# A change to a kernel

A Trainium2 kernel in raw Bass. Each change is traced through the code before it is run; then its result is given, and at the end why.

## The inputs

From the reference program:

~~~python
kernel_name = 'mk_decoder_postln_d1_seqx_r4_000eb5'
~~~

The reference program's inputs, by name, type and shape:

~~~text
x: float32 [1, 2048, 256]
ctx_1024: float32 [1, 1601, 256]
L0_attn_Wq: float32 [256, 512]
L0_attn_Wk: float32 [256, 512]
L0_attn_Wv: float32 [256, 512]
L0_attn_Wo: float32 [512, 256]
L0_attn_bo: float32 [256]
L0_xattn_Wq: float32 [256, 256]
L0_xattn_bq: float32 [256]
L0_xattn_Wk: float32 [256, 256]
L0_xattn_bk: float32 [256]
L0_xattn_Wv: float32 [256, 256]
L0_xattn_bv: float32 [256]
L0_xattn_Wo: float32 [256, 256]
L0_xattn_bo: float32 [256]
L0_ffn_gate_w: float32 [16, 256]
L0_ffn_w1: float32 [16, 128, 256]
L0_ffn_w3: float32 [16, 128, 256]
L0_ffn_w2: float32 [16, 256, 128]
L0_ffn_sw1: float32 [128, 256]
L0_ffn_sw3: float32 [128, 256]
L0_ffn_sw2: float32 [256, 128]
~~~

## The kernel

This version passes the check below. Parts that the changes do not touch are left out, as marked.

~~~python
from contextlib import ExitStack
import concourse.bass as bass
from concourse import mybir
F32 = mybir.dt.float32
BF16 = mybir.dt.bfloat16
F32R = mybir.dt.float32r
ALU = mybir.AluOpType
ACT = mybir.ActivationFunctionType
X = mybir.AxisListType.X
P = 128
SEQ, DIM = 2048, 256
KEYS = 1601
TILES = SEQ // P
CHUNK = 512
CHUNKS = SEQ // CHUNK
TPC = CHUNK // P
DK = DIM // P
S_HEADS, S_DH = 8, 64
S_HID = S_HEADS * S_DH
SF = S_HID // P
S_SCALE = S_DH ** -0.5
C_HEADS, C_DH = 16, 16
C_SCALE = C_DH ** -0.5
GROUP = 4
GROUPS = C_HEADS // GROUP
KT = -(-KEYS // P)
LASTK = KEYS - (KT - 1) * P
VW = P // GROUP
SPLIT = 6
LEVELS = 3
SROWS = SPLIT * C_DH
Q_LEVEL = (0, 0, 0, 1, 1, 2)
K_LEVEL = (0, 1, 2, 0, 1, 0)
PIECES = 4
PW = -(-KEYS // PIECES)
UNITS = TPC * GROUP * PIECES
SPLIT_STEPS = 6
LEAD = KT + 4
EXPERTS, HID, TOPK = 16, 128, 4
FFN = EXPERTS + 1
EW = 2 * DK * HID + DIM
W_SLOTS = 4
AHEAD = 3
GATE_FIRST = (CHUNKS - 1) * TPC
EPS = 1e-5
R3 = -(-(5 * 1024 + DK * KEYS + 3 * DK * DIM) // 8) * 8
def krows(kt):
    return P if kt < KT - 1 else LASTK
def buffer(G):
    return (G + 1) % GROUPS
def piece(n):
    at = 0 if n == 0 else PW + (n - 1) * (PW - 1)
    return at, PW if n == 0 else PW - 1
assert sum(piece(n)[1] for n in range(PIECES)) == KEYS and LASTK > 0
def decoder_layer(nc, a, out):
    with ExitStack() as ctx:
        def sb(name, shape, dt=F32):
            return ctx.enter_context(nc.sbuf_tensor(name, shape, dt))
        def sem(name):
            return ctx.enter_context(nc.semaphore(name))
        kparts_d = nc.dram_tensor("kparts_d", (LEVELS, DIM, KEYS), BF16).ap()
        qparts_d = nc.dram_tensor("qparts_d", (LEVELS, DIM, SEQ), BF16).ap()
        psum = ctx.enter_context(nc.psum_tensor("psum", [P, 8 * CHUNK], F32))
        def bank(n, w=1):
            return psum[:, n * CHUNK:(n + w) * CHUNK]
        MAX_BANKS = (3, 6, 7)
        ST_BANKS = 3
        x_sb = sb("x_sb", [P, TILES, DIM])
        numT = sb("numT", [P, CHUNK])
        attn = sb("attn", [P, TPC, GROUPS, GROUP, C_DH])
        attnT = sb("attnT", [P, DK, CHUNK])
        wo_c = sb("wo_c", [P, DK, DIM])
        den_rec = sb("den_rec", [P, TPC, GROUP, 1])
        ident = sb("ident", [P, P])
        ident_b = sb("ident_b", [P, P], BF16)
        half_neg = sb("half_neg", [P, TPC])
        stats = sb("stats", [P, TPC, 6])
        meanvar = sb("meanvar", [P, TPC, 2])
        var_eps = sb("var_eps", [P, TPC])
        rstd = sb("rstd", [P, TPC])
        bq_c = sb("bq_c", [P, DK])
        bk_c = sb("bk_c", [P, DK])
        small = sb("small", [P, 64])
        mpart = sb("mpart", [P, 2, TPC * GROUP, PIECES])
        negmax = sb("negmax", [P, TPC * GROUP])
        nres = sb("nres", [P, TPC * GROUP])
        mlev = sb("mlev", [P, TPC, LEVELS, GROUP], BF16)
        maxT = sb("maxT", [LEVELS * GROUP, 2, CHUNK], BF16)
        bo_row = sb("bo_row", [P, DIM])
        bv_row = sb("bv_row", [P, DIM])
        boc_row = sb("boc_row", [P, DIM])
        nkmax = sb("nkmax", [P, SF])
        ksum = sb("ksum", [P, SF])
        krec = sb("krec", [P, SF])
        gate_wT = sb("gate_wT", [P, DK, EXPERTS])
        logits, probs, zero_gate, gate_work, gate_equal, gate_count = (
            sb(name, [P, TILES, EXPERTS]) for name in
            ("logits", "probs", "zero_gate", "gate_work", "gate_equal", "gate_count"))
        top8 = sb("top8", [P, TILES, 8])
        gate_parts = sb("gate_parts", [P, TILES, 2, EXPERTS], F32R)
        sel_f = sb("sel_f", [P, EXPERTS])
        expert_sel = sb("expert_sel", [P, EXPERTS], F32R)
        tanh_h = sb("tanh_h", [P, 2, CHUNK])
        weighted = sb("weighted", [P, CHUNK])
        ffnT = attnT
        in_attention = ExitStack()
        def early(name, shape):
            return in_attention.enter_context(nc.sbuf_tensor(name, shape, F32))
        xT = early("xT", [P, DK, SEQ])
        region3 = early("region3", [P, R3])
        region1 = early("region1", [P, C_HEADS * (KEYS + 1) // 2 + KT * C_HEADS * VW])
        ekT = region1[:, 0:SF * SEQ].rearrange("p (f n) -> p f n", f=SF)
        v_s = region1[:, SF * SEQ:2 * SF * SEQ].rearrange("p (t n) -> p t n", t=TILES)
        KW = C_HEADS * KEYS // 2
        kstack = region1[:, 0:KW].bitcast(BF16).rearrange("p (h n) -> p h n", h=C_HEADS)
        vals = region1[:, KW:KW + KT * C_HEADS * VW].rearrange("p (t h w) -> p t h w", t=KT, h=C_HEADS)
        region2 = early("region2", [P, 4 * CHUNK // 2 * GROUP + 3 * GROUP * CHUNK])
        def r2(at, n):
            return region2[:, at:at + n]
        ek = r2(0, TILES * CHUNK).rearrange("p (t n) -> p t n", t=TILES)
        context = r2(TILES * CHUNK, SF * P).rearrange("p (f n) -> p f n", f=SF)
        kf = r2(0, DK * KEYS).rearrange("p (f n) -> p f n", f=DK)
        kres = r2(DK * KEYS, KEYS)
        kpart = r2(3 * KEYS + 1, 3 * KEYS + 3).bitcast(BF16)[:, 0:DK * LEVELS * KEYS].rearrange(
            "p (k f n) -> p k f n", k=LEVELS, f=DK)
        qexp = r2(0, 2 * S_HID).rearrange("p (b n) -> p b n", b=2)
        qnorm = r2(1024, 2 * S_HID).rearrange("p (b n) -> p b n", b=2)
        qsT = r2(2048, 2 * S_HID).rearrange("p (b n) -> p b n", b=2)
        resid = r2(3072, 2 * DIM).rearrange("p (b n) -> p b n", b=2)
        qf = r2(3584, DK * CHUNK)
        qres = r2(4608, DK * CHUNK)
        qpart = r2(5632, LEVELS * DK * CHUNK // 2).bitcast(BF16).rearrange("p (k n) -> p k n", k=LEVELS)
        qstack = r2(3 * GROUP * CHUNK, 4 * GROUP * CHUNK // 2).bitcast(BF16).rearrange("p (b h n) -> p b h n", b=4, h=GROUP)
        prob = r2(0, 3 * GROUP * CHUNK).rearrange("p (b h n) -> p b h n", b=3, h=GROUP)
        def r3(at, n, **k):
            return region3[:, at:at + n]
        wq_s, wk_s, wv_s = (r3(1024 * n, 1024).rearrange("p (k n) -> p k n", k=DK) for n in range(3))
        wo_s = r3(3072, 1024).rearrange("p (f n) -> p f n", f=SF)
        fold = r3(4096, 1024).rearrange("p (f n) -> p f n", f=SF)
        ctxT = r3(5120, DK * KEYS).rearrange("p (k n) -> p k n", k=DK)
        wq_c, wk_c, wv_c = (r3(5120 + DK * KEYS + 512 * n, 512).rearrange("p (k n) -> p k n", k=DK)
                            for n in range(3))
        in_attention.close()
        x2_hi = sb("x2_hi", [P, DK, SEQ], F32R)
        x2_lo = sb("x2_lo", [P, DK, SEQ], F32R)
        comb = sb("comb", [P, SEQ], F32R)
        w_raw = sb("w_raw", [P, W_SLOTS, EW])
        blend_s = sb("blend_s", [P, CHUNK])
        sb("rest_of_region3", [P, R3 - DK * SEQ - SEQ - W_SLOTS * EW - CHUNK])
        w_hi = sb("w_hi", [P, FFN, EW], F32R)
        w_lo = sb("w_lo", [P, FFN, EW], F32R)
        act_hi = sb("act_hi", [P, 2, CHUNK], F32R)
        act_lo = sb("act_lo", [P, 2, CHUNK], F32R)
        act_h = sb("act_h", [P, 2, CHUNK])
        silu_h = sb("silu_h", [P, CHUNK])
        def sems(*names):
            return [sem(n) for n in names]
        ld_xT, ld_wk, ld_wv, ld_wq, ld_wo, ld_x, ld_ctx, ld_cw, ld_bias, ld_woc = sems(
            "ld_xT", "ld_wk", "ld_wv", "ld_wq", "ld_wo", "ld_x", "ld_ctx", "ld_cw", "ld_bias", "ld_woc")
        (consts_ready, zeros_ready, x_biased, kT_ready, kmax_ready, k_exp, v_ready, v_copied, ekT_ready,
         ek_copied, ctx_ready, ctx_copied, fold_ready, fold_copied) = sems(
            "consts_ready", "zeros_ready", "x_biased", "kT_ready", "kmax_ready", "k_exp", "v_ready",
            "v_copied", "ekT_ready", "ek_copied", "ctx_ready", "ctx_copied", "fold_ready", "fold_copied")
        kc_ready, kc_copied, k_split, k_written, k_stacked, vc_ready, vc_copied = sems(
            "kc_ready", "kc_copied", "k_split", "k_written", "k_stacked", "vc_ready", "vc_copied")
        (q_ready, q_centred, q_exp, qn_ready, qT_ready, qT_copied, y_ready, y_read, b_var, b_rstd,
         x1_ready, x1T_ready, x1T_copied, qp_ready, qf_copied, q_split, q_written) = sems(
            "q_ready", "q_centred", "q_exp", "qn_ready", "qT_ready", "qT_copied", "y_ready", "y_read",
            "b_var", "b_rstd", "x1_ready", "x1T_ready", "x1T_copied", "qp_ready", "qf_copied", "q_split",
            "q_written")
        q_stacked = sems(*(f"q_stacked{g}" for g in range(GROUPS)))
        (max_scores, max_read, max_split, maxT_ready, maxT_copied, max_stacked, st_ready, p_ready,
         pv_done, num_copied, den_ready, attn_ready, co_ready, co_read, c_var, c_rstd, x2_ready, x2T_ready,
         x2T_copied) = sems(
            "max_scores", "max_read", "max_split", "maxT_ready", "maxT_copied", "max_stacked",
            "st_ready", "p_ready", "pv_done", "num_copied", "den_ready", "attn_ready", "co_ready", "co_read",
            "c_var", "c_rstd", "x2_ready", "x2T_ready", "x2T_copied")
        gate_centred, gate_exp, zero_ready = sems("gate_centred", "gate_exp", "zero_ready")
        ld_w = sems(*(f"ld_w{n}" for n in range(W_SLOTS)))
        w_hi_ready, w_lo_ready, x2_hi_ready, x2_lo_ready, logits_copied, comb_copied, gate_turned, gate_ready = sems(
            "w_hi_ready", "w_lo_ready", "x2_hi_ready", "x2_lo_ready", "logits_copied", "comb_copied",
            "gate_turned", "gate_ready")
        blend_ready, blend_copied, weighted_ready, act_ready, act_hi_ready, act_lo_ready = sems(
            "blend_ready", "blend_copied", "weighted_ready", "act_ready", "act_hi_ready", "act_lo_ready")
        sel_ready, x1_biased, attnT_ready, attnT_copied = sems("sel_ready", "x1_biased", "attnT_ready", "attnT_copied")
        (logits_ready, h_ready, tanh_ready, h_read,
         act_done, ffn_copied, ffnN_ready, ffnN_read, d_var, d_rstd, out_ready, out_written) = sems(
            "logits_ready", "h_ready", "tanh_ready",
            "h_read", "act_done", "ffn_copied", "ffnN_ready", "ffnN_read",
            "d_var", "d_rstd", "out_ready", "out_written")
        vec_step = sem("vec_step")
        pool_step = sem("pool_step")
        block = ctx.enter_context(nc.Block())
        def units_until(step):
            return min(CHUNKS * GROUPS * UNITS, -(-UNITS * (step + 1 + LEAD) // KT))
        STEPS = CHUNKS * GROUPS * KT
        @block.sync
        def _(sp):
            sp.dma_start(xT[:, :, :], a["xT"].rearrange("(k p) n -> p k n", p=P)).then_inc(ld_xT, 16)
            sp.dma_start(wv_s, a["L0_attn_Wv"].rearrange("(k p) n -> p k n", p=P)).then_inc(ld_wv, 16)
            sp.dma_start(ctxT, a["ctxT"].rearrange("(k p) n -> p k n", p=P)).then_inc(ld_ctx, 16)
            sp.dma_start(wq_s, a["L0_attn_Wq"].rearrange("(k p) n -> p k n", p=P)).then_inc(ld_wq, 16)
            for w, name in ((wq_c, "L0_xattn_Wq"), (wk_c, "L0_xattn_Wk"), (wv_c, "L0_xattn_Wv")):
                sp.dma_start(w, a[name].rearrange("(k p) n -> p k n", p=P)).then_inc(ld_cw, 16)
            sp.dma_start(wo_c[:, :, :], a["L0_xattn_Wo"].rearrange("(k p) n -> p k n", p=P)).then_inc(ld_woc, 16)
            sp.wait_ge(k_split, 1)
            for k in range(LEVELS):
                sp.dma_start(kparts_d[k].rearrange("(f p) n -> p f n", p=P), kpart[:, k]).then_inc(k_written, 16)
            sp.wait_ge(k_written, 16 * LEVELS)
            for b in range(SPLIT):
                sp.dma_start(kstack[C_DH * b:C_DH * b + C_DH, :, :],
                             kparts_d[K_LEVEL[b]].rearrange("(h d) n -> d h n", d=C_DH)).then_inc(k_stacked, 16)
            def load_weights(e):
                slot = e % W_SLOTS
                if e >= W_SLOTS:
                    sp.wait_ge(w_lo_ready, e - W_SLOTS + 1)
                for n, name in enumerate(("w1T", "w3T")):
                    src = a[name][:, e, :] if e < EXPERTS else a["s" + name]
                    sp.dma_start(w_raw[:, slot, n * DK * HID:(n + 1) * DK * HID].rearrange("p (k n) -> p k n", k=DK),
                                 src.rearrange("(k p) n -> p k n", p=P)).then_inc(ld_w[slot], 16)
                sp.dma_start(w_raw[:, slot, 2 * DK * HID:EW],
                             a["w2T"][:, e, :] if e < EXPERTS else a["sw2T"]).then_inc(ld_w[slot], 16)
            def stack_queries(G):
                c, g = divmod(G, GROUPS)
                if G == GROUPS - 1:
                    sp.wait_ge(q_written, 16 * CHUNKS)
                if G >= 4:
                    sp.wait_ge(st_ready, GROUP * KT * (G - 3))
                for b in range(SPLIT):
                    sp.dma_start(
                        qstack[C_DH * b:C_DH * b + C_DH, buffer(G), :, :],
                        qparts_d[Q_LEVEL[b], g * GROUP * C_DH:(g + 1) * GROUP * C_DH,
                                 c * CHUNK:(c + 1) * CHUNK].rearrange("(h d) n -> d h n", d=C_DH)
                    ).then_inc(q_stacked[g], 16)
            def stack_max(G):
                sp.wait_ge(maxT_copied, G + 1)
                for k in range(LEVELS):
                    sp.dma_start(qstack[SROWS + k:SROWS + k + 1, buffer(G), :, :],
                                 maxT[GROUP * k:GROUP * k + GROUP, G % 2, :]).then_inc(max_stacked, 16)
# ... lines 240 to 248 left out
            for G in range(n + 2):
# ... lines 250 to 253 left out
                if G == 2:
                    sp.wait_ge(vc_ready, KT)
                    for e in range(W_SLOTS):
                        load_weights(e)
# ... lines 258 to 266 left out
            def link(ins):
                n[0] += 1
                ins.then_inc(pool_step, 1)
                pool.wait_ge(pool_step, n[0])
# ... lines 271 to 292 left out
            def inverse_deviation(var, done, t, w):
                pool.wait_ge(var, t + 1)
                at = t % TPC if w == 1 else 0
                pool.tensor_tensor(rstd[:, at:at + w], var_eps[:, at:at + w], half_neg[:, 0:w],
                                   ALU.pow).then_inc(done, 1)
            def second_part_x2(c, k):
                pool.wait_ge(x2_hi_ready, DK * c + k + 1)
                part = (slice(None), k, slice(c * CHUNK, (c + 1) * CHUNK))
                pool.tensor_tensor(x2_lo[part], attnT[:, k, :], x2_hi[part].bitcast(F32),
                                   ALU.subtract).then_inc(x2_lo_ready, 1)
            def second_part_w(e):
                pool.wait_ge(w_hi_ready, e + 1)
                pool.tensor_tensor(w_lo[:, e, :], w_raw[:, e % W_SLOTS, :], w_hi[:, e, :].bitcast(F32),
                                   ALU.subtract).then_inc(w_lo_ready, 1)
# ... lines 307 to 324 left out
        def _(act):
# ... lines 326 to 371 left out
            def copy_max(G):
                act.wait_ge(maxT_ready, G + 1)
                if G >= 2:
                    act.wait_ge(max_stacked, 16 * LEVELS * (G - 1))
                act.activation(maxT[:, G % 2, :], bank(5).bitcast(BF16)[0:LEVELS * GROUP, 0:CHUNK],
                               ACT.Copy).then_inc(maxT_copied, 1)
            def copy_num(G):
                act.wait_ge(pv_done, KT * (G + 1))
                if G >= 1:
                    act.wait_ge(den_ready, G)
                act.activation(numT[:, :], bank(4), ACT.Copy).then_inc(num_copied, 1)
            def copy_attnT(c, k):
                act.wait_ge(attnT_ready, DK * c + k + 1)
                if c >= 1:
                    act.wait_ge(logits_ready, c)
                    act.wait_ge(x2_lo_ready, DK * c)
                act.activation(attnT[:, k, :], bank(5), ACT.Copy).then_inc(attnT_copied, 1)
            def copy_x2T(c, k):
                act.wait_ge(x2T_ready, DK * c + k + 1)
                if k == 0:
                    act.wait_ge(co_ready, 2 * (c + 1))
                act.activation(attnT[:, k, :], bank(5), ACT.Copy).then_inc(x2T_copied, 1)
                act.wait_ge(x2T_copied, DK * c + k + 1)
                act.activation(x2_hi[:, k, c * CHUNK:(c + 1) * CHUNK], attnT[:, k, :], ACT.Copy).then_inc(x2_hi_ready, 1)
            def copy_logits(c):
                act.wait_ge(logits_ready, c + 1)
                act.activation(logits[:, TPC * c:TPC * (c + 1), :].rearrange("p t e -> p (t e)"),
                               bank(5)[:, 0:TPC * EXPERTS], ACT.Copy).then_inc(logits_copied, 1)
            def exp_gate(call, lo, hi):
                act.wait_ge(gate_centred, call)
                act.activation(gate_work[:, lo:hi, :], gate_work[:, lo:hi, :], ACT.Exp).then_inc(gate_exp, 1)
            def first_part_w(e):
                act.wait_ge(ld_w[e % W_SLOTS], 16 * 3 * (e // W_SLOTS + 1))
                act.activation(w_hi[:, e, :], w_raw[:, e % W_SLOTS, :], ACT.Copy).then_inc(w_hi_ready, 1)
            copy_max(0)
            act.wait_ge(q_written, 16 * CHUNKS)
            for G in range(CHUNKS * GROUPS):
                c, g = divmod(G, GROUPS)
                for kt in range(KT):
                    s = KT * G + kt
                    r = krows(kt)
                    if s >= 3:
# ... lines 414 to 439 left out
            def copy_ffn(c):
                act.wait_ge(act_done, FFN * (c + 1))
                if c == 0:
                    act.wait_ge(logits_ready, CHUNKS)
                    act.wait_ge(x2_lo_ready, DK * CHUNKS)
                else:
                    act.wait_ge(ffnN_ready, 2 * c)
                for d in range(DK):
                    act.activation(ffnT[:, d, :], bank(6 + d), ACT.Copy).then_inc(ffn_copied, 1)
# ... lines 449 to 482 left out
        def _(pe):
# ... lines 484 to 502 left out
                                       start=(k == 0), stop=(k == DK - 1))
                    mm.then_inc(v_ready, 1)
                if t >= 1:
                    u = t - 1
                    pe.wait_ge(k_exp, 4)
                    if u >= 2:
                        pe.wait_ge(ek_copied, u - 1)
                    for f in range(SF):
                        mm = pe.transpose(bank(4 + u % 2)[:, f * P:(f + 1) * P], ekT[:, f, u * P:(u + 1) * P],
                                          ident[:, :])
                    mm.then_inc(ekT_ready, 1)
            pe.wait_ge(v_copied, TILES)
            pe.wait_ge(ek_copied, TILES)
            for f in range(SF):
                for t in range(TILES):
                    mm = pe.matmul(bank(6)[:, f * P:(f + 1) * P], v_s[:, t, f * P:(f + 1) * P],
                                   ek[:, t, f * P:(f + 1) * P], start=(t == 0), stop=(t == TILES - 1))
            mm.then_inc(ctx_ready, 1)
            pe.wait_ge(ld_ctx, 16)
            pe.wait_ge(ld_cw, 16 * 3)
            for f in range(DK):
                if f == 1:
                    pe.wait_ge(fold_copied, 1)
                for n in range(0, KEYS, CHUNK):
                    w = min(CHUNK, KEYS - n)
                    for k in range(DK):
                        mm = pe.matmul(bank(4 * f + n // CHUNK)[:, 0:w], wk_c[:, k, f * P:(f + 1) * P],
                                       ctxT[:, k, n:n + w], start=(k == 0), stop=(k == DK - 1))
                mm.then_inc(kc_ready, 1)
                if f == 0:
                    pe.wait_ge(ctx_copied, 2)
                    pe.wait_ge(ld_wo, 16)
                    for j in range(SF):
                        mm = pe.matmul(bank(4 + j // 2)[:, (j % 2) * DIM:(j % 2 + 1) * DIM], context[:, j, :],
                                       wo_s[:, j, :], start=True, stop=True)
                    mm.then_inc(fold_ready, 1)
            pe.wait_ge(ld_wq, 16)
            pe.wait_ge(kc_copied, 2)
            for i in range(TILES + 13):
                if i < TILES:
                    if i >= 2:
                        pe.wait_ge(q_centred, i - 1)
                    for k in range(DK):
                        mm = pe.matmul(bank(i % 2), xT[:, k, i * P:(i + 1) * P], wq_s[:, k, :],
                                       start=(k == 0), stop=(k == DK - 1))
                    mm.then_inc(q_ready, 1)
                t = i - 2
                if 0 <= t < TILES:
                    pe.wait_ge(qn_ready, t + 1)
                    if t >= 2:
                        pe.wait_ge(qT_copied, t - 1)
                    for f in range(SF):
                        mm = pe.transpose(bank(2 + t % 2)[:, f * P:(f + 1) * P],
                                          qnorm[:, t % 2, f * P:(f + 1) * P], ident[:, :])
                    mm.then_inc(qT_ready, 1)
                t = i - 3
                if 0 <= t < TILES:
                    pe.wait_ge(qT_copied, t + 1)
                    if t >= 1:
                        pe.wait_ge(y_read, t)
                    for f in range(SF):
                        mm = pe.matmul(bank(4)[:, 0:DIM], qsT[:, t % 2, f * P:(f + 1) * P], fold[:, f, :],
                                       start=(f == 0), stop=(f == SF - 1))
                    mm.then_inc(y_ready, 1)
                t = i - 6
                if 0 <= t < TILES:
                    pe.wait_ge(x1_ready, t + 1)
                    if t >= 1:
                        pe.wait_ge(x1T_copied, t)
                    for k in range(DK):
                        mm = pe.transpose(bank(5)[:, k * P:(k + 1) * P], x_sb[:, t, k * P:(k + 1) * P], ident[:, :])
                    mm.then_inc(x1T_ready, 1)
                if (i - 10) % TPC == 0 and 0 <= (i - 10) // TPC < CHUNKS:
                    c = (i - 10) // TPC
                    pe.wait_ge(x1T_copied, TPC * (c + 1))
                    if c >= 1:
                        pe.wait_ge(qf_copied, DK * c)
                    for f in range(DK):
                        for k in range(DK):
                            mm = pe.matmul(bank(6 + f), wq_c[:, k, f * P:(f + 1) * P],
                                           xT[:, k, c * CHUNK:(c + 1) * CHUNK], start=(k == 0), stop=(k == DK - 1))
                    mm.then_inc(qp_ready, 1)
                t = i - TILES
                if 0 <= t < KT:
                    if t == 0:
                        pe.wait_ge(q_centred, TILES)
                    if t >= 2:
                        pe.wait_ge(vc_copied, t - 1)
                    r = krows(t)
                    for k in range(DK):
                        mm = pe.matmul(bank(t % 2)[0:r, 0:DIM], ctxT[:, k, t * P:t * P + r], wv_c[:, k, :],
                                       start=(k == 0), stop=(k == DK - 1))
                    mm.then_inc(vc_ready, 1)
            def max_unit(u):
                G, v = divmod(u, UNITS)
                qt, rest = divmod(v, GROUP * PIECES)
                j, n = divmod(rest, PIECES)
                g = G % GROUPS
                at, w = piece(n)
                if v == 0:
                    pe.wait_ge(q_stacked[g], 16 * SPLIT * (G // GROUPS + 1))
                if u >= len(MAX_BANKS):
                    pe.wait_ge(max_read, u - len(MAX_BANKS) + 1)
                pe.matmul(bank(MAX_BANKS[u % len(MAX_BANKS)])[:, 0:w], qstack[0:SROWS, buffer(G), j, qt * P:(qt + 1) * P],
                          kstack[0:SROWS, g * GROUP + j, at:at + w], start=True, stop=True).then_inc(max_scores, 1)
            def turn_max(G):
                pe.wait_ge(max_split, G + 1)
                if G >= 1:
                    pe.wait_ge(maxT_copied, G)
                for t in range(TPC):
                    mm = pe.transpose(bank(5).bitcast(BF16)[0:LEVELS * GROUP, t * P:(t + 1) * P],
                                      mlev[:, t, :, :].rearrange("p k h -> p (k h)"), ident_b[:, :])
                mm.then_inc(maxT_ready, 1)
            def scores(s, j):
                G, kt = divmod(s, KT)
                g, r = G % GROUPS, krows(kt)
                n = GROUP * s + j
                if kt == 0 and j == 0:
                    pe.wait_ge(max_stacked, 16 * LEVELS * (G + 1))
                if n >= ST_BANKS:
                    pe.wait_ge(p_ready, n - ST_BANKS + 1)
                pe.matmul(bank(n % ST_BANKS)[0:r], kstack[0:SROWS + LEVELS, g * GROUP + j, kt * P:kt * P + r],
                          qstack[0:SROWS + LEVELS, buffer(G), j, :], start=True, stop=True).then_inc(st_ready, 1)
            def weigh(s):
                G, kt = divmod(s, KT)
                g, r = G % GROUPS, krows(kt)
                pe.wait_ge(p_ready, GROUP * (s + 1))
                if kt == 0 and G >= 1:
                    pe.wait_ge(num_copied, G)
                for j in range(GROUP):
                    mm = pe.matmul(bank(4)[VW * j:VW * (j + 1)], vals[0:r, kt, g * GROUP + j, :],
                                   prob[0:r, s % 3, j, :], start=(kt == 0), stop=(kt == KT - 1))
                mm.then_inc(pv_done, 1)
            def turn_num(G):
                pe.wait_ge(num_copied, G + 1)
                if G + 1 < CHUNKS * GROUPS:
                    pe.wait_ge(maxT_copied, G + 2)
                else:
                    pe.wait_ge(attn_ready, G)
                for t in range(TPC):
                    mm = pe.transpose(bank(5)[:, t * P:(t + 1) * P], numT[:, t * P:(t + 1) * P], ident[:, :])
                mm.then_inc(den_ready, 1)
            def turn_attn(c, k):
                pe.wait_ge(attn_ready, GROUPS * (c + 1))
                if k >= 1:
                    pe.wait_ge(attnT_copied, DK * c + k)
                for t in range(TPC):
                    mm = pe.transpose(bank(5)[:, t * P:(t + 1) * P],
                                      attn[:, t, 2 * k:2 * k + 2, :, :].rearrange("p g h d -> p (g h d)"), ident[:, :])
                mm.then_inc(attnT_ready, 1)
            def out_proj(c, half):
                n = 2 * c + half
                pe.wait_ge(attnT_copied, DK * (c + 1))
                if half == 1:
                    pe.wait_ge(co_read, n)
                if n == 0:
                    pe.wait_ge(ld_woc, 16)
                for q in range(2):
                    t = 2 * half + q
                    for k in range(DK):
                        mm = pe.matmul(bank(5)[:, q * DIM:(q + 1) * DIM], attnT[:, k, t * P:(t + 1) * P],
                                       wo_c[:, k, :], start=(k == 0), stop=(k == DK - 1))
                mm.then_inc(co_ready, 1)
            def turn_x2(c, k):
                pe.wait_ge(x2_ready, TPC * (c + 1))
                if k == 0 and c + 1 < CHUNKS:
                    pe.wait_ge(attn_ready, GROUPS * (c + 1) + 1)
                if k >= 1:
                    pe.wait_ge(x2T_copied, DK * c + k)
                for t in range(TPC):
                    mm = pe.transpose(bank(5)[:, t * P:(t + 1) * P],
                                      x_sb[:, TPC * c + t, k * P:(k + 1) * P], ident[:, :])
                mm.then_inc(x2T_ready, 1)
            def gate_logits(c):
                pe.wait_ge(x2T_copied, DK * (c + 1))
                if c == 0:
                    pe.wait_ge(ld_bias, 16 * 7)
                for t in range(TPC):
                    for k in range(DK):
                        mm = pe.matmul(bank(5)[:, t * EXPERTS:(t + 1) * EXPERTS], attnT[:, k, t * P:(t + 1) * P],
                                       gate_wT[:, k, :], start=(k == 0), stop=(k == DK - 1))
                mm.then_inc(logits_ready, 1)
            def turn_gate(call, lo, hi, banks):
                pe.wait_ge(gate_ready, call)
                for t in range(lo, hi):
                    n = t - lo
                    mm = pe.transpose(bank(banks[n // TPC])[0:2 * EXPERTS, n % TPC * P:(n % TPC + 1) * P],
                                      gate_parts[:, t, :, :].bitcast(F32).rearrange("p a e -> p (a e)"), ident[:, :])
                mm.then_inc(gate_turned, 1)
            pe.wait_ge(qf_copied, DK * CHUNKS)
            pe.wait_ge(vc_copied, KT)
            pe.wait_ge(k_stacked, 16 * SPLIT)
            pe.wait_ge(zeros_ready, 3)
            for u in range(units_until(-1)):
                max_unit(u)
            turn_max(0)
            for s in range(STEPS):
                G, kt = divmod(s, KT)
                c, g = divmod(G, GROUPS)
                units = list(range(units_until(s - 1), units_until(s)))
                for u in units[0:1]:
                    max_unit(u)
                scores(s, 0)
                scores(s, 1)
                for u in units[1:2]:
                    max_unit(u)
                scores(s, 2)
                for u in units[2:3]:
                    max_unit(u)
                if s >= 1:
                    weigh(s - 1)
                scores(s, 3)
                for u in units[3:]:
                    max_unit(u)
                if kt == 2 and G >= 1:
                    turn_num(G - 1)
                if g == 0 and c >= 1:
                    if kt in (4, 5):
                        turn_attn(c - 1, kt - 4)
                    if kt in (6, 7):
                        out_proj(c - 1, kt - 6)
                if g == 1 and c >= 1 and kt in (4, 5):
                    turn_x2(c - 1, kt - 4)
                if g == 1 and c >= 1 and kt == 6:
                    gate_logits(c - 1)
                if kt == 10 and G + 1 < CHUNKS * GROUPS:
                    if g == 0 and c >= 1:
                        pe.wait_ge(co_read, 2 * c)
                    elif g == 1 and c >= 1:
                        pe.wait_ge(logits_copied, c)
                    elif G >= 1:
                        pe.wait_ge(attn_ready, G)
                    turn_max(G + 1)
            weigh(STEPS - 1)
            turn_gate(1, 0, GATE_FIRST, MAX_BANKS)
            pe.wait_ge(sel_ready, 1)
            def blend(i):
                c, e = divmod(i, FFN)
                if e == 0:
                    pe.wait_ge(comb_copied, 3 if c == CHUNKS - 1 else 2)
                if i == 0:
                    pe.wait_ge(num_copied, CHUNKS * GROUPS)
                elif e < EXPERTS:
                    pe.wait_ge(blend_copied, EXPERTS * c + e)
                if e < EXPERTS:
                    pe.matmul(bank(4), expert_sel[0:2 * EXPERTS, e:e + 1].broadcast_to([2 * EXPERTS, P]),
                              comb[0:2 * EXPERTS, c * CHUNK:(c + 1) * CHUNK],
                              start=True, stop=True).then_inc(blend_ready, 1)
            def hidden(i):
                c, e = divmod(i, FFN)
                if i >= 2:
                    pe.wait_ge(h_read, i - 1)
                if c == 0:
                    pe.wait_ge(w_lo_ready, e + 1)
                if e == 0:
                    pe.wait_ge(x2_lo_ready, DK * (c + 1))
                for b in range(2):
                    for k in range(DK):
                        col = slice((b * DK + k) * HID, (b * DK + k + 1) * HID)
                        tok = (slice(None), k, slice(c * CHUNK, (c + 1) * CHUNK))
                        out_bank = bank(2 * (i % 2) + b)
                        pe.matmul(out_bank, w_hi[:, e, col], x2_hi[tok], start=(k == 0), stop=False)
                        pe.matmul(out_bank, w_hi[:, e, col], x2_lo[tok], start=False, stop=False)
                        mm = pe.matmul(out_bank, w_lo[:, e, col], x2_hi[tok], start=False, stop=(k == DK - 1))
                mm.then_inc(h_ready, 1)
            def second(i):
                c, e = divmod(i, FFN)
                if e == 0 and c >= 1:
                    pe.wait_ge(ffn_copied, DK * c)
                pe.wait_ge(act_hi_ready, i + 1)
                cols = [slice(2 * DK * HID + d * P, 2 * DK * HID + (d + 1) * P) for d in range(DK)]
                for d in range(DK):
                    pe.matmul(bank(6 + d), w_hi[:, e, cols[d]], act_hi[:, i % 2, :], start=(e == 0), stop=False)
                    pe.matmul(bank(6 + d), w_lo[:, e, cols[d]], act_hi[:, i % 2, :], start=False, stop=False)
                pe.wait_ge(act_lo_ready, i + 1)
                for d in range(DK):
                    mm = pe.matmul(bank(6 + d), w_hi[:, e, cols[d]], act_lo[:, i % 2, :],
                                   start=False, stop=(e == FFN - 1))
                mm.then_inc(act_done, 1)
            def turn_ffn(c, half):
                n = 2 * c + half
                pe.wait_ge(ffn_copied, DK * (c + 1))
                if n >= 1:
                    pe.wait_ge(ffnN_read, n)
                else:
                    pe.wait_ge(comb_copied, 3)
                for q in range(2):
                    t = 2 * half + q
                    for d in range(DK):
                        mm = pe.transpose(bank(5)[:, q * DIM + d * P:q * DIM + (d + 1) * P],
                                          ffnT[:, d, t * P:(t + 1) * P], ident[:, :])
                mm.then_inc(ffnN_ready, 1)
            for i in range(CHUNKS * FFN + 1):
                c, e = divmod(i, FFN)
                if i < CHUNKS * FFN:
                    blend(i)
                    hidden(i)
                if i >= 1:
                    second(i - 1)
                if i == 0:
                    turn_num(CHUNKS * GROUPS - 1)
                if i in (1, 2):
                    turn_attn(CHUNKS - 1, i - 1)
                if i in (3, 4):
                    out_proj(CHUNKS - 1, i - 3)
                if i in (6, 7):
                    turn_x2(CHUNKS - 1, i - 6)
                if i == 8:
                    gate_logits(CHUNKS - 1)
                if i == 12:
                    turn_gate(2, GATE_FIRST, TILES, (5,))
                if c >= 1 and c < CHUNKS and e in (2, 4):
                    turn_ffn(c - 1, e // 2 - 1)
            for half in range(2):
                turn_ffn(CHUNKS - 1, half)
        @block.vector
        def _(dve):
            n = [0]
            def link(ins):
                n[0] += 1
                ins.then_inc(vec_step, 1)
                dve.wait_ge(vec_step, n[0])
            for f in range(SF):
                dve.wait_ge(kT_ready, f + 1)
                dve.tensor_reduce(nkmax[:, f:f + 1], bank(4 * (f % 2), 4), X, ALU.max, negate=True).then_inc(kmax_ready, 1)
            for t in range(TILES):
                dve.wait_ge(v_ready, t + 1)
                dve.tensor_copy(v_s[:, t, :], bank(t % 4)).then_inc(v_copied, 1)
            dve.wait_ge(k_exp, SF)
            link(dve.reciprocal(krec[:, :], ksum[:, :]))
            dve.wait_ge(ctx_ready, 1)
            dve.wait_ge(zeros_ready, 1)
            for half in (0, S_DH):
                dve.tensor_copy(context[half:half + S_DH, :, half:half + S_DH],
                                bank(6)[half:half + S_DH, :].rearrange("p (f n) -> p f n", f=SF)
                                [:, :, half:half + S_DH]).then_inc(ctx_copied, 1)
            dve.wait_ge(fold_ready, 1)
            for j in range(SF):
                ins = dve.tensor_scalar(fold[:, j, :], bank(4 + j // 2)[:, (j % 2) * DIM:(j % 2 + 1) * DIM],
                                        krec[:, j:j + 1], S_SCALE, ALU.mult, ALU.mult)
            ins.then_inc(fold_copied, 1)
            for f in range(DK):
                dve.wait_ge(kc_copied, f + 1)
                link(dve.tensor_scalar(kf[:, f, :], kf[:, f, :], C_SCALE, None, ALU.mult))
                link(dve.tensor_copy(kpart[:, 0, f, :], kf[:, f, :]))
                link(dve.tensor_tensor(kres, kf[:, f, :], kpart[:, 0, f, :], ALU.subtract))
                link(dve.tensor_copy(kpart[:, 1, f, :], kres))
                link(dve.tensor_tensor(kres, kres, kpart[:, 1, f, :], ALU.subtract))
                ins = dve.tensor_copy(kpart[:, 2, f, :], kres)
                if f == DK - 1:
                    ins.then_inc(k_split, 1)
                else:
                    link(ins)
            dve.wait_ge(k_written, 16 * LEVELS)
            def norm_stats(r, at, last, signal):
                link(dve.bn_stats(stats[:, at, :], r))
                link(dve.bn_aggr(meanvar[:, at, :], stats[:, at, :]))
            qmax = [small[:, 32 * b:32 * b + S_HEADS] for b in range(2)]
            qsum = [small[:, 32 * b + 8:32 * b + 8 + S_HEADS] for b in range(2)]
            qrec = [small[:, 32 * b + 16:32 * b + 16 + S_HEADS] for b in range(2)]
            def heads(ap):
                return ap.rearrange("p (h d) -> p h d", h=S_HEADS)
            def spread(ap):
                return ap.rearrange("p (h o) -> p h o", o=1).broadcast_to([P, S_HEADS, S_DH])
            for i in range(TILES + 13):
                t = i - 4
                if 0 <= t < TILES:
                    dve.wait_ge(y_ready, t + 1)
                    dve.wait_ge(x_biased, t + 1)
                    if t >= 2:
                        dve.wait_ge(x1_ready, t - 1)
                    dve.tensor_tensor(resid[:, t % 2, :], bank(4)[:, 0:DIM], x_sb[:, t, :], ALU.add).then_inc(y_read, 1)
                    dve.wait_ge(y_read, t + 1)
                    norm_stats(resid[:, t % 2, :], t % TPC, None, None)
                    dve.tensor_scalar(var_eps[:, t % TPC:t % TPC + 1], meanvar[:, t % TPC, 1:2], EPS, None,
                                      ALU.add).then_inc(b_var, 1)
                t = i - 5
                if 0 <= t < TILES:
                    dve.wait_ge(b_rstd, t + 1)
                    dve.tensor_scalar(x_sb[:, t, :], resid[:, t % 2, :], meanvar[:, t % TPC, 0:1],
                                      rstd[:, t % TPC:t % TPC + 1], ALU.subtract, ALU.mult).then_inc(x1_ready, 1)
                if i < TILES:
                    dve.wait_ge(q_ready, i + 1)
                    if i >= 2:
                        dve.wait_ge(q_centred, i - 1)
                        dve.wait_ge(qn_ready, i - 1)
                    link(dve.tensor_reduce(qmax[i % 2], heads(bank(i % 2)), X, ALU.max))
                    dve.tensor_tensor(heads(qexp[:, i % 2, :]), heads(bank(i % 2)), spread(qmax[i % 2]),
                                      ALU.subtract).then_inc(q_centred, 1)
                t = i - 1
                if 0 <= t < TILES:
                    dve.wait_ge(q_exp, t + 1)
                    link(dve.tensor_reduce(qsum[t % 2], heads(qexp[:, t % 2, :]), X, ALU.add))
                    link(dve.reciprocal(qrec[t % 2], qsum[t % 2]))
                    if t >= 2:
                        dve.wait_ge(qT_ready, t - 1)
                    dve.tensor_tensor(heads(qnorm[:, t % 2, :]), heads(qexp[:, t % 2, :]), spread(qrec[t % 2]),
                                      ALU.mult).then_inc(qn_ready, 1)
                t = i - TILES
                if 0 <= t < KT:
                    r = krows(t)
                    if t == 0:
                        dve.wait_ge(zeros_ready, 3)
                        dve.wait_ge(ld_bias, 16 * 7)
                    dve.wait_ge(vc_ready, t + 1)
                    dve.tensor_tensor(vals[0:r, t, :, 0:C_DH],
                                      bank(t % 2)[0:r, 0:DIM].rearrange("p (h d) -> p h d", h=C_HEADS),
                                      bv_row[0:r, :].rearrange("p (h d) -> p h d", h=C_HEADS),
                                      ALU.add).then_inc(vc_copied, 1)
                if (i - 12) % TPC == 0 and 0 <= (i - 12) // TPC < CHUNKS:
                    c = (i - 12) // TPC
                    dve.wait_ge(qf_copied, DK * (c + 1))
                    if c >= 1:
                        dve.wait_ge(q_written, 16 * c)
                    link(dve.tensor_copy(qpart[:, 0, :], qf))
                    link(dve.tensor_tensor(qres, qf, qpart[:, 0, :], ALU.subtract))
                    link(dve.tensor_copy(qpart[:, 1, :], qres))
                    link(dve.tensor_tensor(qres, qres, qpart[:, 1, :], ALU.subtract))
                    dve.tensor_copy(qpart[:, 2, :], qres).then_inc(q_split, 1)
            def read_max(u):
                w = piece(u % PIECES)[1]
                dve.wait_ge(max_scores, u + 1)
                v = u % UNITS
                dve.tensor_reduce(mpart[:, u // UNITS % 2, v // PIECES, v % PIECES:v % PIECES + 1], bank(MAX_BANKS[u % len(MAX_BANKS)])[:, 0:w], X,
                                  ALU.max).then_inc(max_read, 1)
            def split_max(G, n):
# ... lines 929 to 931 left out
                if n == 0:
                    dve.wait_ge(max_read, UNITS * (G + 1))
                    ins = dve.tensor_reduce(negmax[:, :], mpart[:, G % 2, :, :], X, ALU.max, negate=True)
                elif n == 1:
# ... lines 936 to 944 left out
                else:
                    dve.tensor_copy(lev[2], res).then_inc(max_split, 1)
                if n < SPLIT_STEPS - 1:
                    link(ins)
            def divide(G):
                dve.wait_ge(den_ready, G + 1)
                num = bank(5).rearrange("p (t h w) -> p t h w", t=TPC, h=GROUP)
                link(dve.reciprocal(den_rec[:, :, :, :], num[:, :, :, C_DH:C_DH + 1]))
                if G >= GROUPS:
                    dve.wait_ge(attnT_ready, DK * (G // GROUPS))
                dve.tensor_tensor(attn[:, :, G % GROUPS, :, :], num[:, :, :, 0:C_DH],
                                  den_rec[:, :, :, :].broadcast_to([P, TPC, GROUP, C_DH]),
                                  ALU.mult).then_inc(attn_ready, 1)
            def add_residual(c, half, ready, read):
                k = 2 * c + half
                dve.wait_ge(ready, k + 1)
                at = TPC * c + 2 * half
                dve.tensor_tensor(x_sb[:, at:at + 2, :], bank(5).rearrange("p (t n) -> p t n", t=2),
                                  x_sb[:, at:at + 2, :], ALU.add).then_inc(read, 1)
                dve.wait_ge(read, k + 1)
                for q in range(2):
                    norm_stats(x_sb[:, at + q, :], 2 * half + q, None, None)
            def normalise(c, rsig, done):
                dve.wait_ge(rsig, c + 1)
                for t in range(TPC):
                    dve.tensor_scalar(x_sb[:, TPC * c + t, :], x_sb[:, TPC * c + t, :], meanvar[:, t, 0:1],
                                      rstd[:, t:t + 1], ALU.subtract, ALU.mult).then_inc(done, 1)
            def add_eps(sig):
                dve.tensor_scalar(var_eps[:, :], meanvar[:, :, 1], EPS, None, ALU.add).then_inc(sig, 1)
# ... lines 974 to 995 left out
            def reads(lo, hi, tail_chunk=None, tail_at=0):
                for u in range(lo, hi):
                    read_max(u)
                    if tail_chunk is not None and tail_at + u - lo < 11 + TPC:
                        chunk_tail(tail_chunk, tail_at + u - lo)
                    if u >= UNITS and u % UNITS < SPLIT_STEPS:
                        split_max(u // UNITS - 1, u % UNITS)
                    if u == CHUNKS * GROUPS * UNITS - 1:
                        for step in range(SPLIT_STEPS):
                            split_max(u // UNITS, step)
            def wide(ap, n):
                return ap.rearrange("p (t o) -> p t o", o=1).broadcast_to([P, n, EXPERTS])
            def gate_softmax(call, lo, hi):
                n = hi - lo
                one, work, p = small[:, 0:n], gate_work[:, lo:hi, :], probs[:, lo:hi, :]
                dve.wait_ge(logits_copied, hi // TPC)
                link(dve.tensor_reduce(one, logits[:, lo:hi, :], X, ALU.max))
                dve.tensor_tensor(work, logits[:, lo:hi, :], wide(one, n), ALU.subtract).then_inc(gate_centred, 1)
                dve.wait_ge(gate_exp, call)
                link(dve.tensor_reduce(one, work, X, ALU.add))
                link(dve.reciprocal(one, one))
                link(dve.tensor_tensor(p, work, wide(one, n), ALU.mult))
# ... lines 1018 to 1021 left out
                def flat(ap):
                    return ap.rearrange("p t e -> p (t e)")
# ... lines 1024 to 1048 left out
            for s in range(STEPS):
                G, kt = divmod(s, KT)
                c, g = divmod(G, GROUPS)
                lo, hi = units_until(s - 1), units_until(s)
# ... lines 1053 to 1114 left out
    def arr(x):
        return np.ascontiguousarray(x)
# ... lines 1117 to 1129 left out
def kernel(**inputs):
# ... lines 1131 to 1136 left out
    aps = {k: nc.dram_tensor(f"in_{k}", v.shape, mybir.dt.from_np(v.dtype), kind="ExternalInput").ap()
           for k, v in given.items()}
    out = nc.dram_tensor("out_dram", (SEQ, DIM), F32, kind="ExternalOutput").ap()
# ... lines 1140 to 1143 left out
~~~

## The check

Each version is built for the chip and then run in the instruction-level simulator with its race detector on. The run must end, and the outputs must be finite and agree with the reference within bounds. A version can fail by a data race, a semaphore race, a deadlock, NaN or inf, wrong values, a read of memory that it has not written, or a refusal by the build. The simulator fills memory that was never written with NaN and refuses most reads of bytes that still belong to an earlier tile.

## Change 1, to the kernel above

~~~diff
--- before.py
+++ after.py
@@ -35,7 +35,7 @@
 PW = -(-KEYS // PIECES)
 UNITS = TPC * GROUP * PIECES
 SPLIT_STEPS = 6
-LEAD = KT + 4
+LEAD = KT + 3
 EXPERTS, HID, TOPK = 16, 128, 4
 FFN = EXPERTS + 1
 EW = 2 * DK * HID + DIM
@@ -695,7 +695,8 @@
             pe.wait_ge(zeros_ready, 3)
             for u in range(units_until(-1)):
                 max_unit(u)
-            turn_max(0)
+                if u == UNITS + SPLIT_STEPS + 2:
+                    turn_max(0)
             for s in range(STEPS):
                 G, kt = divmod(s, KT)
                 c, g = divmod(G, GROUPS)
@@ -725,7 +726,7 @@
                     turn_x2(c - 1, kt - 4)
                 if g == 1 and c >= 1 and kt == 6:
                     gate_logits(c - 1)
-                if kt == 10 and G + 1 < CHUNKS * GROUPS:
+                if kt == 11 and G + 1 < CHUNKS * GROUPS:
                     if g == 0 and c >= 1:
                         pe.wait_ge(co_read, 2 * c)
                     elif g == 1 and c >= 1:
~~~

### Trace

1. The diff, hunk by hunk.
   - `LEAD = KT + 3`: alters `units_until`, used by PE and DVE. It touches the order of `max_unit`/`read_max`, banks 3, 6, 7, `max_scores`, `max_read`, and where `split_max` falls.
   - Preamble: `turn_max(0)` moves from after the unit loop to after unit `UNITS + SPLIT_STEPS + 2`. It touches bank 5, `mlev`, `max_split`, `maxT_ready`.
   - Main PE loop: `turn_max(G + 1)` and its guards move from `kt == 10` to `kt == 11`. They touch bank 5, `co_read`, `logits_copied`, `attn_ready`.

2. Constants. `KT` = 13, `UNITS` = 4·4·4 = 64, `STEPS` = 208. `LEAD` falls from 17 to 16. `units_until(-1)` was ceil(64·17/13) = 84 and becomes ceil(64·16/13) = 79. Both engines call the same function: DVE has `lo, hi = units_until(s - 1), units_until(s)`. Its call before the loop is left out.

3. Does the preamble still emit `turn_max(0)`? Units run 0..78 and the test is u == 72, so it runs once. It needs `pe.wait_ge(max_split, G + 1)`, which is 1. DVE runs `split_max(0, n)` for u = 64..69 under `u % UNITS < SPLIT_STEPS`, so the sixth part follows `read_max(69)`, which needs `max_scores` 70. PE has issued 73 units, and unit 72 itself waits only for `max_read` 72-3+1 = 70, incremented by reads 0..69. The wait is met without a later PE instruction. Units 73..78 follow and need only reads.

4. Who else uses bank 5 there? Units use `MAX_BANKS = (3, 6, 7)`. The earlier x1 transposes into bank 5 are behind `x1T_copied`, waited before `qp_ready`, and the preamble waits `qf_copied`. ACT reads it in `copy_max(0)` after `maxT_ready` 1. The first score waits `max_stacked` 48, so the chain transpose, copy, DMA, score is intact.

5. Does the steady `turn_max(G + 1)` have its split? It needs `max_split` G+2, signalled at u = 64(G+2)+5 = 64G+133. At kt 11 PE has issued ceil(64·(13G+28)/13) = 64G+138 units, so 64G+133 is among them. At the old kt 10 with the new lead the count would be 64G+133, ending at unit 64G+132, one short; the third hunk is therefore needed and sufficient. DVE reads units 133..137 (plus 64G) in the same step, and unit 137 needs only read 134.

6. Trips: G = 0, s = 11, count 138, needed unit 133. G = 7, s = 102, count 586, needed 581. G = 13, s = 180, count 970, needed 965. G = 14, s = 193: all 1024 units are out from s = 191, and the `u == CHUNKS * GROUPS * UNITS - 1` branch has run all six parts for group 15.

7. Is bank 5 free at kt 11? For g = 0, `co_read` 2c follows `out_proj` at kt 6, 7; for g = 1, `logits_copied` c follows `gate_logits` at kt 6; otherwise `attn_ready` G follows `turn_num` at kt 2. No other bank 5 writer stands between kt 10 and the next group's kt 2, where `turn_num` waits `maxT_copied`.

8. Do the buffers suffer? Group G's first unit now issues at s = 13G-16, later than before, and `qstack` reuse stays guarded by `st_ready` for group G-4. `mpart` alternates by group; its old half is reduced at the next group's first unit, on DVE in order with `link`.

9. Can ACT block PE? `scores(s, 3)` needs `p_ready` 4s+1, the first exponential of step s. If ACT ran `copy_max(G + 1)` before any exponential of kt 11, it would wait for a transpose behind that score and hang. After that exponential, it is safe. The call is in the left-out ACT lines, so printed code does not fix its place.

10. Unit counts per step: the 4-unit step moves from kt 8 to kt 9; the others have 5. `chunk_tail` is paced by these units, and its body and its call are left out. `out_proj` at kt 6, 7 and `turn_x2` at kt 4, 5 lie before the moved step. The kt 11 guard gives `co_read` one step more.

11. Weighing: no printed access loses its order, and unit, split and transpose counts shift together by one step. The riskiest new access is the bank 5 transpose at kt 11, closed by the guards of step 7 and the count 64G+138. The remaining risk is a hang from ACT's unseen `copy_max` slot. The forecast is a pass.

Verdict before the run: it passes the check (chance of passing: 69 in 100).

### Result

The version passed the check.

## Why change 1 passed

A near version deadlocked:

~~~text
DeadlockException: Deadlock detected!
simulate(): machine quiescent with 34 timeline(s) still parked — deadlock:
  core 0 I-11759: parked on SemWait { wait: SyncWait { sync_type: semaphore, id: 152, ant_name: Some("max_scores"), wait_mode: sem_ge_imm, wait_value: Some(134), wait_reg: None }, receive_overhead_ns: 7 }
  core 0 I-123: parked on SemWait { wait: SyncWait { sync_type: semaphore, id: 156, ant_name: Some("maxT_copied"), wait_mode: sem_ge_imm, wait_value: Some(2), wait_reg: None }, receive_overhead_ns: 0 }
[cut]
~~~

From that version to this one:

~~~diff
--- before.py
+++ after.py
@@ -727,5 +727,5 @@
                 if g == 1 and c >= 1 and kt == 6:
                     gate_logits(c - 1)
-                if kt == 10 and G + 1 < CHUNKS * GROUPS:
+                if kt == 11 and G + 1 < CHUNKS * GROUPS:
                     if g == 0 and c >= 1:
                         pe.wait_ge(co_read, 2 * c)
~~~

The easiest place to break is the pairing of `units_until` with the step at which PE runs `turn_max(G + 1)`. With `LEAD = KT + 3`, PE has issued ceil(64·(s + 17)/13) max units after the units of step s. `turn_max(1)` waits `pe.wait_ge(max_split, G + 1)`, here 2. That increment is the sixth part of `split_max(1, n)`, which DVE runs after `read_max(133)`. `read_max(133)` waits for `max_scores` 134.

At `kt == 11` of group 0, s = 11 gives 138 units, 0 to 137, so unit 133 precedes the transpose on PE. In general the count is 64G + 138 and the needed unit is 64G + 133, until the count is capped at 1024.

The near version kept `kt == 10`. There s = 10 gives 133 units, 0 to 132. PE waits for a split that needs unit 133, which PE itself issues only later. The message shows a wait on `max_scores` 134, which fits DVE's `read_max(133)`. The wait on `maxT_copied` 2 is likely `stack_max(1)` on the sync queue. PE's own wait is not in the printed part.

The rule is plain in the code: an instruction on an in-order queue must not wait for something that a later instruction on that queue produces. The line that differs, `if kt == 11 and G + 1 < CHUNKS * GROUPS:`, keeps it.

On a chip. No chip run of this version is shown, and a pass in the simulator leaves that open.

The trace in hindsight. The forecast was right. Step 5 decided it: it found 64G + 133 units at kt 10, one short of unit 64G + 133, and 64G + 138 at kt 11. The near version's wait for `max_scores` 134 is that shortage at G = 0.

Step 10 is false in "the others have 5": all 1024 units are out by s = 191, so steps 192 to 207 have none. It is also false in saying that the call of `chunk_tail` is left out: `reads` prints `chunk_tail(tail_chunk, tail_at + u - lo)`, and among what is left out are its body and the calls of `reads`. The verdict does not depend on either.

Step 9 rested on the left-out place of ACT's `copy_max` call, and step 10 on the left-out body of `chunk_tail` and the left-out calls of `reads`. The pass settles both doubts for the simulator's run: no hang arises there. Step 2 also left DVE's call before the loop open, and the pass shows that it supplies enough reads.

To carry over. When a lead constant or the step of a waiting instruction changes in a software pipeline, recount at that step whether the same queue has already issued the last unit that the wait depends on, through every engine in between.
